# A change to a kernel

A Trainium2 kernel in Tile for eight cores. Each change is traced through the code before it is run; then its result is given, and at the end why.

## The inputs

From the reference program:

~~~python
kernel_name = 'mk_seq_postln_d1_jaxref_r8_f42381'
~~~

The reference program's inputs, by name, type and shape, before any split over the cores:

~~~text
L0_attn_hidden_states: bfloat16 [4, 512, 512]
L0_attn_wq: bfloat16 [512, 512]
L0_attn_bq: bfloat16 [512]
L0_attn_wk: bfloat16 [512, 512]
L0_attn_bk: bfloat16 [512]
L0_attn_wv: bfloat16 [512, 512]
L0_attn_bv: bfloat16 [512]
L0_attn_wl: bfloat16 [512, 512]
L0_attn_bl: bfloat16 [512]
L0_ffn_w1: bfloat16 [1376, 512]
L0_ffn_w2: bfloat16 [1376, 512]
L0_ffn_w3: bfloat16 [512, 1376]
~~~

## The kernel

This version passes the check below.

~~~python
import numpy as np
from concourse import mybir
from concourse.masks import make_identity
bf = mybir.dt.bfloat16
f32 = mybir.dt.float32
i16 = mybir.dt.int16
A = mybir.AluOpType
F = mybir.ActivationFunctionType
X = mybir.AxisListType.X
NF4 = np.array([-1.0, -0.6961928009986877, -0.5250730514526367, -0.39491748809814453,
                -0.28444138169288635, -0.18477343022823334, -0.09105003625154495, 0.0,
                0.07958029955625534, 0.16093020141124725, 0.24611230194568634,
                0.33791524171829224, 0.44070982933044434, 0.5626170039176941,
                0.7229568362236023, 1.0], dtype=np.float32)
BOUNDS = (NF4[:-1] + NF4[1:]) * np.float32(0.5)
KEY = 32767.0
GROUPS = [list(range(8))]
def _bf16(v):
    u = np.array(v, np.float32).view(np.uint32)
    u = (u + 0x7FFF + ((u >> 16) & 1)) & 0xFFFF0000
    return float(u.astype(np.uint32).view(np.float32))
def _steps():
    out = [None] * 15
    at = 0.0
    for k in range(7, 15):
        d = _bf16(float(NF4[k + 1]) - at)
        at += d
        out[k] = (float(BOUNDS[k]) * KEY, A.is_gt, d)
    at = 0.0
    for k in range(6, -1, -1):
        d = _bf16(float(NF4[k]) - at)
        at += d
        out[k] = (float(BOUNDS[k]) * KEY, A.is_le, d)
    return out
def input_shard_spec():
    a = ("core_a", "core_b", "hbm")
    return {
        "L0_attn_hidden_states": (("core_a", "core_b"), "hbm", None),
        "L0_ffn_w1": (None, a),
        "L0_ffn_w2": (None, a),
        "L0_ffn_w3": (a, None),
    }
def kernel(tc, ins, outs):
    nc = tc.nc
    V, S, P, T = nc.vector, nc.scalar, nc.gpsimd, nc.tensor
    x = ins["L0_attn_hidden_states"].rearrange("a s c -> (a s) c")
    w1, w2, w3 = ins["L0_ffn_w1"], ins["L0_ffn_w2"], ins["L0_ffn_w3"]
    out = outs[0].rearrange("a s c -> (a s) c")
    with tc.sbuf_pool(name="cst", bufs=1) as cst, tc.sbuf_pool(name="wk", bufs=2) as wk, \
            tc.sbuf_pool(name="stp", bufs=4) as stp, \
            tc.psum_pool(name="pd", bufs=3) as pd, tc.psum_pool(name="pq", bufs=1) as pq, \
            tc.psum_pool(name="ps", bufs=1) as ps:
        wa = cst.tile([128, 11, 2, 64], bf, name="wa")
        wb = cst.tile([128, 768], bf, name="wb")
        P.memset(wa[96:128, 10], 0.0)
        P.memset(wb[32:64, 640:768], 0.0)
        P.memset(wb[96:128, 640:768], 0.0)
        for i, w in enumerate((w1, w2)):
            nc.sync.dma_start(out=wa[:, 0:10, i, :], in_=w[0:1280, :].rearrange("(t p) c -> p t c", p=128))
            nc.scalar.dma_start(out=wa[0:96, 10, i, :], in_=w[1280:1376, :])
        w3f = w3.rearrange("d h -> (d h)").rearrange("(r f) -> r f", f=2752)
        nc.scalar.dma_start(out=wb[0:32, :], in_=w3f[:, 0:768])
        nc.scalar.dma_start(out=wb[32:64, 0:640], in_=w3f[:, 768:1408])
        nc.scalar.dma_start(out=wb[64:96, :], in_=w3f[:, 1344:2112])
        nc.scalar.dma_start(out=wb[96:128, 0:640], in_=w3f[:, 2112:2752])
        xT = cst.tile([128, 4, 256], bf, name="xT")
        nc.sync.dma_start_transpose(xT[:], x)
        xTp = cst.tile([128, 4, 2, 4, 32], bf, name="xTp")
        for n in range(4):
            P.tensor_copy(xTp[:, n], xT[:, n, :].rearrange("p (t j c) -> p t c j", t=2, c=4))
        wqkvT = []
        for n in ("q", "k", "v"):
            t = cst.tile([128, 4, 512], bf, name=f"w{n}T")
            nc.sync.dma_start_transpose(t[:], ins[f"L0_attn_w{n}"][:, :])
            wqkvT.append(t)
        xtok = cst.tile([128, 2, 512], bf, name="xtok")
        nc.sync.dma_start(out=xtok[:], in_=x.rearrange("(t p) c -> p t c", p=128))
        bias = cst.tile([128, 3, 512], bf, name="bias")
        P.memset(bias[:], 0.0)
        for i, n in enumerate(("q", "k", "v")):
            nc.sync.dma_start(out=bias[0:1, i, :], in_=ins[f"L0_attn_b{n}"].rearrange("(a n) -> a n", a=1))
        ident = cst.tile([128, 128], bf, name="ident")
        make_identity(nc, ident[:])
        one0 = cst.tile([128, 128], bf, name="one0")
        P.memset(one0[:], 0.0)
        P.memset(one0[0:1, :], 1.0)
        epsn = cst.tile([128, 2], f32, name="epsn")
        P.memset(epsn[:, 0:1], 1e-5)
        P.memset(epsn[:, 1:2], -0.5)
        qk = []
        for t in range(2):
            pair = []
            for n in range(2):
                z = cst.tile([128, 16, 32, 2], bf, name=f"qk{t}{n}")
                P.memset(z[:], 0.0)
                pair.append(z)
            qk.append(pair)
        v2 = []
        for t in range(2):
            z = cst.tile([128, 32, 18], bf, name=f"v2{t}")
            P.memset(z[:], 1.0)
            v2.append(z)
        steps = _steps()
        def keys(w, nblk, name):
            am = cst.tile([128, nblk], f32, name=f"am{name}")
            V.tensor_reduce(am[:], w, axis=X, op=A.max, apply_absolute_value=True)
            rc = cst.tile([128, nblk], f32, name=f"rc{name}")
            V.tensor_scalar(rc[:], am[:], 1.2e-38, None, op0=A.max)
            V.reciprocal(rc[:], rc[:])
            key = cst.tile([128, nblk, 64], i16, name=f"key{name}")
            V.scalar_tensor_tensor(key[:], w, KEY, rc[:].unsqueeze(2).broadcast_to([128, nblk, 64]),
                                   op0=A.mult, op1=A.mult)
            return am, key
        def dequant(w, nblk, name, banks):
            am, key = keys(w, nblk, name)
            kf = key[:].rearrange("p b c -> p (b c)")
            acc = [pd.tile([128, 512], f32, name=f"acc{name}{i}", tag="pd") for i in range(len(banks))]
            for n, (th, op, d) in enumerate(steps):
                s = stp.tile([128, nblk * 64], bf, name="step" + name)
                V.tensor_scalar(s[:], kf, th, d, op0=op, op1=A.mult)
                for i, (lo, hi) in enumerate(banks):
                    T.matmul(acc[i][:, 0:(hi - lo)], lhsT=ident[:], rhs=s[:, lo:hi], start=(n == 0), stop=(n == 14))
            dq = cst.tile([128, nblk, 64], bf, name=f"dq{name}")
            for i, (lo, hi) in enumerate(banks):
                b0, b1 = lo // 64, hi // 64
                V.tensor_tensor(out=dq[:, b0:b1, :], in0=acc[i][:, 0:(hi - lo)].rearrange("p (b c) -> p b c", c=64),
                                in1=am[:, b0:b1].unsqueeze(2).broadcast_to([128, b1 - b0, 64]), op=A.mult)
            return dq
        W12 = cst.tile([128, 8, 1376], bf, name="W12")
        W3T = cst.tile([128, 8, 11, 64], bf, name="W3T")
        dqa = dequant(wa[:].rearrange("p t w c -> p (t w) c"), 22, "a", [(0, 512), (512, 1024), (1024, 1408)])
        m12 = cst.tile([128, 1376], bf, name="m12")
        for c0, c1 in ((0, 4), (4, 8), (8, 11)):
            pt = pd.tile([128, 512], bf, name="pta", tag="pd")
            h0, h1 = 128 * c0, min(128 * c1, 1376)
            for t in range(c0, c1):
                k = 128 if t < 10 else 96
                T.transpose(pt[:, (t - c0) * 128:(t - c0) * 128 + k],
                            dqa[0:k, 2 * t:2 * t + 2, :].rearrange("p w c -> p (w c)"), ident[0:k, 0:k])
            S.copy(m12[:, h0:h1], pt[:, 0:h1 - h0])
        with tc.collective(replica_groups=GROUPS, shared_outs=[W12[:]], sems=1) as cc:
            inc = cc.remote_dma_broadcast_einops(W12[:], m12[:], remote_sem=cc.sems[0], repeat="R p f -> S p R f")
            cc.wait_inc(cc.sems[0], inc, acquire=[W12[:]])
        dqb = dequant(wb[:].rearrange("p (b c) -> p b c", c=64), 12, "b", [(0, 512), (512, 768)])
        db = dqb[:].rearrange("p b c -> p (b c)")
        m3 = cst.tile([128, 11, 64], bf, name="m3")
        P.memset(m3[96:128, 10, :], 0.0)
        m3v = m3[:].rearrange("p t (r b) -> p t b r", b=2)
        for b in range(2):
            pt = pd.tile([128, 512], bf, name="ptb", tag="pd")
            for xx in range(6):
                lo = xx * 128 + 32 * b
                m = min(128, 768 - lo)
                T.transpose(pt[0:m, xx * 64:(xx + 1) * 64], db[64 * b:64 * b + 64, lo:lo + m],
                            ident[64 * b:64 * b + 64, 64 * b:64 * b + 64])
            if b == 1:
                T.transpose(pt[96:128, 384:448], db[64:128, 0:32], ident[64:128, 64:128])
            pv = pt[:, 0:384].rearrange("p (x a r) -> p x a r", a=2, r=32)
            if b == 0:
                S.copy(m3v[:, 0:6, 0, :], pv[:, :, 0, :])
            else:
                S.copy(m3v[:, 0:5, 1, :], pv[:, 0:5, 0, :])
                S.copy(m3v[0:96, 5, 1, :], pv[0:96, 5, 0, :])
                S.copy(m3v[96:128, 5, 1, :], pt[96:128, 416:448])
            S.copy(m3v[:, 6:10, b, :], pv[:, 0:4, 1, :])
            S.copy(m3v[0:96, 10, b, :], pv[0:96, 4, 1, :])
        with tc.collective(replica_groups=GROUPS, shared_outs=[W3T[:]], sems=1) as cc:
            inc = cc.remote_dma_broadcast_einops(W3T[:].rearrange("p r t d -> p r (t d)"),
                                                 m3[:].rearrange("p t d -> p (t d)"),
                                                 remote_sem=cc.sems[0], repeat="R p f -> S p R f")
            cc.wait_inc(cc.sems[0], inc, acquire=[W3T[:]])
        x1s = []
        x1T = cst.tile([128, 8, 256], bf, name="x1T")
        def layernorm(r, o):
            st = wk.tile([128, 6], f32, name="st")
            V.bn_stats(st[:], r)
            mv = wk.tile([128, 2], f32, name="mv")
            V.bn_aggr(mv[:], st[:])
            rs = wk.tile([128, 1], f32, name="rs")
            P.tensor_tensor(out=rs[:], in0=mv[:, 1:2], in1=epsn[:, 0:1], op=A.add)
            P.tensor_tensor(out=rs[:], in0=rs[:], in1=epsn[:, 1:2], op=A.pow)
            V.tensor_scalar(o, r, mv[:, 0:1], rs[:], op0=A.subtract, op1=A.mult)
        for t in range(2):
            tok = slice(128 * t, 128 * t + 128)
            nat = xT[:, :, tok]
            prm = xTp[:, :, t].rearrange("p n c j -> p n (c j)")
            sc = []
            for n in range(3):
                pp = pq.tile([128, 512], f32, name="pqkv", tag="pq")
                for c in range(4):
                    T.matmul(pp[:], lhsT=nat[:, c] if n < 2 else prm[:, c], rhs=wqkvT[n][:, c, :],
                             start=(c == 0), stop=False)
                T.matmul(pp[:], lhsT=one0[:], rhs=bias[:, n, :], start=False, stop=True)
                if n < 2:
                    S.copy(qk[t][n][:, :, 0:16, :].rearrange("p a d b -> p a b d"),
                           pp[:].rearrange("p (a b d) -> p a b d", a=16, b=2))
                    z = wk.tile([128, 32, 32], bf, name=f"qkT{n}")
                    V.transpose(z[:].rearrange("p j h -> p (j h)").bitcast(f32).rearrange("p (j a) -> p a j", a=16),
                                qk[t][n][:].rearrange("p a d b -> p (a d b)").bitcast(f32).rearrange("p (a d) -> p a d", a=16))
                    sc.append(z)
                else:
                    vt = wk.tile([128, 512], bf, name="vt")
                    S.copy(vt[:], pp[:])
                    V.transpose(v2[t][:].rearrange("p j d -> p (j d)").bitcast(f32).rearrange("p (j d) -> p d j", d=9)[:, 0:8, :],
                                vt[:].bitcast(f32).rearrange("p (t d) -> p d t", d=8))
            qT, kT = sc
            big = ps.tile([128, 4, 512], f32, name="big", tag="ps")
            for m in range(8):
                for c in range(4):
                    for g in range(4):
                        gs = slice(32 * g, 32 * g + 32)
                        T.matmul(big[32 * c:32 * c + 32, g, 32 * m:32 * m + 32], lhsT=qT[gs, 4 * m + c, :],
                                 rhs=kT[gs, 4 * m + c, :], start=True, stop=True)
            sv = big[:, :, 0:256].rearrange("p g (m t) -> p g m t", t=32)
            mx = wk.tile([128, 4, 8], f32, name="mx")
            V.tensor_reduce(mx[:], sv, axis=X, op=A.max)
            df = wk.tile([128, 32, 32], f32, name="df")
            V.tensor_tensor(out=df[:].rearrange("p (g m) t -> p g m t", g=4), in0=sv,
                            in1=mx[:].unsqueeze(3).broadcast_to([128, 4, 8, 32]), op=A.subtract)
            pr = wk.tile([128, 16, 32, 2], bf, name="pr")
            S.activation(pr[:].rearrange("p a t b -> p a b t"), df[:].rearrange("p (a b) t -> p a b t", b=2),
                         F.Exp, scale=0.25)
            pT = wk.tile([128, 16, 32, 2], bf, name="pT")
            V.transpose(pT[:].rearrange("p a t b -> p (a t b)").bitcast(f32),
                        pr[:].rearrange("p a t b -> p (a t b)").bitcast(f32))
            for g in range(4):
                for m in range(8):
                    for c in range(4):
                        cs = slice(32 * c, 32 * c + 32)
                        j = 8 * g + m
                        T.matmul(big[32 * g:32 * g + 32, c, 256 + 17 * m:256 + 17 * m + 17], lhsT=pT[cs, j // 2, :, j % 2],
                                 rhs=v2[t][cs, j, 0:17], start=True, stop=True)
            cv = big[:, :, 256:392].rearrange("p c (m d) -> p c m d", d=17)
            rc = wk.tile([128, 4, 8], f32, name="rcs")
            V.reciprocal(rc[:], cv[:, :, :, 16])
            cn = wk.tile([128, 8, 4, 16], bf, name="cn")
            V.tensor_tensor(out=cn[:].rearrange("p m c d -> p c m d"), in0=cv[:, :, :, 0:16],
                            in1=rc[:].unsqueeze(3).broadcast_to([128, 4, 8, 16]), op=A.mult)
            ct = wk.tile([128, 512], bf, name="ct")
            V.transpose(ct[:].bitcast(f32).rearrange("p (h d) -> p d h", d=8),
                        cn[:].rearrange("p m c d -> p (m c d)").bitcast(f32).rearrange("p (j d) -> p d j", d=8))
            r = wk.tile([128, 512], f32, name="res")
            V.tensor_tensor(out=r[:], in0=ct[:], in1=xtok[:, t, :], op=A.add)
            x1 = cst.tile([128, 512], bf, name=f"x1{t}")
            layernorm(r[:], x1[:])
            x1s.append(x1)
            pt = pd.tile([128, 8, 128], bf, name="ptx", tag="pd")
            xd = wk.tile([128, 8, 2, 64], bf, name="xd")
            S.copy(xd[:], x1[:].rearrange("p (r c) -> p r c", c=64).unsqueeze(2).broadcast_to([128, 8, 2, 64]))
            for q in range(8):
                T.transpose(pt[:, q, :], xd[:, q].rearrange("p a c -> p (a c)"), ident[:])
            V.tensor_copy(x1T[:, :, tok], pt[:])
        po = [pd.tile([128, 512], f32, name=f"po{t}", tag="pd") for t in range(2)]
        for pi in range(6):
            tiles = [h for h in (2 * pi, 2 * pi + 1) if h < 11]
            gu = ps.tile([128, 4, 512], f32, name="gu", tag="ps")
            pg = gu[:, 2 * (pi % 2)]
            pu = gu[:, 2 * (pi % 2) + 1]
            n = len(tiles)
            mm = 128 if n == 2 else 96
            for i, h in enumerate(tiles):
                m = 128 if h < 10 else 96
                for q in range(8):
                    T.matmul(pg[0:m, 256 * i:256 * i + 256], lhsT=W12[0:64, q, 128 * h:128 * h + m], rhs=x1T[0:64, q, :],
                             start=(q == 0), stop=(q == 7))
                    T.matmul(pu[0:m, 256 * i:256 * i + 256], lhsT=W12[64:128, q, 128 * h:128 * h + m], rhs=x1T[64:128, q, :],
                             start=(q == 0), stop=(q == 7))
            sg = wk.tile([128, 512], bf, name="sg")
            S.activation(sg[0:mm, 0:256 * n], pg[0:mm, 0:256 * n], F.Silu)
            hT = wk.tile([128, 512], bf, name="hT")
            V.tensor_tensor(out=hT[0:mm, 0:256 * n], in0=sg[0:mm, 0:256 * n], in1=pu[0:mm, 0:256 * n], op=A.mult)
            for i, h in enumerate(tiles):
                m = 128 if h < 10 else 96
                for t in range(2):
                    T.matmul(po[t][:], lhsT=hT[0:m, 256 * i + 128 * t:256 * i + 128 * t + 128], rhs=W3T[0:m, :, h, :],
                             start=(h == 0), stop=(h == 10))
        every = cst.tile([128, 8, 2, 512], bf, name="every")
        ov = out.rearrange("(r t p) c -> p r t c", p=128, t=2)
        with tc.collective(replica_groups=GROUPS, shared_outs=[every[:]], sems=2) as cc:
            for t in range(2):
                r = wk.tile([128, 512], f32, name="res")
                V.tensor_tensor(out=r[:], in0=po[t][:], in1=x1s[t][:], op=A.add)
                y = wk.tile([128, 512], bf, name="y")
                layernorm(r[:], y[:])
                inc = cc.remote_dma_broadcast_einops(every[:, :, t, :], y[:], remote_sem=cc.sems[t], repeat="R p f -> S p R f")
            for t in range(2):
                cc.wait_inc(cc.sems[t], inc, acquire=[every[:, :, t, :]])
        for t in range(2):
            nc.sync.dma_start(out=ov[:, :, t, :], in_=every[:, :, t, :])
~~~

## The check

Each version is built for the chip and then run in the instruction-level simulator with its race detector on. The run must end, and the outputs must be finite and agree with the reference within bounds. A version can fail by a data race, a semaphore race, a deadlock, NaN or inf, wrong values, a read of memory that it has not written, or a refusal by the build. The simulator fills memory that was never written with NaN and refuses most reads of bytes that still belong to an earlier tile. Tile gives a tile its slot at its first write; tiles of one tag take their slots in the order in which the code first writes them, while other ready work may be reordered; a deadlock over slots is found when the kernel is built.

## Change 1, to the kernel above

~~~diff
--- before.py
+++ after.py
@@ -15,6 +15,8 @@
 BOUNDS = (NF4[:-1] + NF4[1:]) * np.float32(0.5)
 KEY = 32767.0
 GROUPS = [list(range(8))]
+ACT_A = (2, 5, 9, 12)
+ACT_B = (1, 4, 7, 9, 11, 13)
 def _bf16(v):
     u = np.array(v, np.float32).view(np.uint32)
     u = (u + 0x7FFF + ((u >> 16) & 1)) & 0xFFFF0000
@@ -42,248 +44,425 @@
     }
 def kernel(tc, ins, outs):
     nc = tc.nc
+    E = mybir.EngineType
+    with tc.sbuf_pool(name="cst", bufs=1) as cst, tc.sbuf_pool(name="wk", bufs=2) as wk, \
+            tc.sbuf_pool(name="stp", bufs=6) as stp, tc.psum_pool(name="pp", bufs=1) as pp, \
+            tc.manual_schedule(engines={E.PE, E.Activation, E.DVE, E.Pool, E.SP}):
+        _body(tc, ins, outs, cst, wk, stp, pp)
+def _body(tc, ins, outs, cst, wk, stp, pp):
+    nc = tc.nc
     V, S, P, T = nc.vector, nc.scalar, nc.gpsimd, nc.tensor
     x = ins["L0_attn_hidden_states"].rearrange("a s c -> (a s) c")
     w1, w2, w3 = ins["L0_ffn_w1"], ins["L0_ffn_w2"], ins["L0_ffn_w3"]
     out = outs[0].rearrange("a s c -> (a s) c")
-    with tc.sbuf_pool(name="cst", bufs=1) as cst, tc.sbuf_pool(name="wk", bufs=2) as wk, \
-            tc.sbuf_pool(name="stp", bufs=4) as stp, \
-            tc.psum_pool(name="pd", bufs=3) as pd, tc.psum_pool(name="pq", bufs=1) as pq, \
-            tc.psum_pool(name="ps", bufs=1) as ps:
-        wa = cst.tile([128, 11, 2, 64], bf, name="wa")
-        wb = cst.tile([128, 768], bf, name="wb")
-        P.memset(wa[96:128, 10], 0.0)
-        P.memset(wb[32:64, 640:768], 0.0)
-        P.memset(wb[96:128, 640:768], 0.0)
-        for i, w in enumerate((w1, w2)):
-            nc.sync.dma_start(out=wa[:, 0:10, i, :], in_=w[0:1280, :].rearrange("(t p) c -> p t c", p=128))
-            nc.scalar.dma_start(out=wa[0:96, 10, i, :], in_=w[1280:1376, :])
-        w3f = w3.rearrange("d h -> (d h)").rearrange("(r f) -> r f", f=2752)
-        nc.scalar.dma_start(out=wb[0:32, :], in_=w3f[:, 0:768])
-        nc.scalar.dma_start(out=wb[32:64, 0:640], in_=w3f[:, 768:1408])
-        nc.scalar.dma_start(out=wb[64:96, :], in_=w3f[:, 1344:2112])
-        nc.scalar.dma_start(out=wb[96:128, 0:640], in_=w3f[:, 2112:2752])
-        xT = cst.tile([128, 4, 256], bf, name="xT")
-        nc.sync.dma_start_transpose(xT[:], x)
-        xTp = cst.tile([128, 4, 2, 4, 32], bf, name="xTp")
-        for n in range(4):
-            P.tensor_copy(xTp[:, n], xT[:, n, :].rearrange("p (t j c) -> p t c j", t=2, c=4))
-        wqkvT = []
-        for n in ("q", "k", "v"):
-            t = cst.tile([128, 4, 512], bf, name=f"w{n}T")
-            nc.sync.dma_start_transpose(t[:], ins[f"L0_attn_w{n}"][:, :])
-            wqkvT.append(t)
-        xtok = cst.tile([128, 2, 512], bf, name="xtok")
-        nc.sync.dma_start(out=xtok[:], in_=x.rearrange("(t p) c -> p t c", p=128))
-        bias = cst.tile([128, 3, 512], bf, name="bias")
-        P.memset(bias[:], 0.0)
-        for i, n in enumerate(("q", "k", "v")):
-            nc.sync.dma_start(out=bias[0:1, i, :], in_=ins[f"L0_attn_b{n}"].rearrange("(a n) -> a n", a=1))
-        ident = cst.tile([128, 128], bf, name="ident")
-        make_identity(nc, ident[:])
-        one0 = cst.tile([128, 128], bf, name="one0")
-        P.memset(one0[:], 0.0)
-        P.memset(one0[0:1, :], 1.0)
-        epsn = cst.tile([128, 2], f32, name="epsn")
-        P.memset(epsn[:, 0:1], 1e-5)
-        P.memset(epsn[:, 1:2], -0.5)
-        qk = []
-        for t in range(2):
-            pair = []
-            for n in range(2):
-                z = cst.tile([128, 16, 32, 2], bf, name=f"qk{t}{n}")
-                P.memset(z[:], 0.0)
-                pair.append(z)
-            qk.append(pair)
-        v2 = []
-        for t in range(2):
-            z = cst.tile([128, 32, 18], bf, name=f"v2{t}")
-            P.memset(z[:], 1.0)
-            v2.append(z)
-        steps = _steps()
-        def keys(w, nblk, name):
-            am = cst.tile([128, nblk], f32, name=f"am{name}")
-            V.tensor_reduce(am[:], w, axis=X, op=A.max, apply_absolute_value=True)
-            rc = cst.tile([128, nblk], f32, name=f"rc{name}")
-            V.tensor_scalar(rc[:], am[:], 1.2e-38, None, op0=A.max)
-            V.reciprocal(rc[:], rc[:])
-            key = cst.tile([128, nblk, 64], i16, name=f"key{name}")
-            V.scalar_tensor_tensor(key[:], w, KEY, rc[:].unsqueeze(2).broadcast_to([128, nblk, 64]),
-                                   op0=A.mult, op1=A.mult)
-            return am, key
-        def dequant(w, nblk, name, banks):
-            am, key = keys(w, nblk, name)
-            kf = key[:].rearrange("p b c -> p (b c)")
-            acc = [pd.tile([128, 512], f32, name=f"acc{name}{i}", tag="pd") for i in range(len(banks))]
-            for n, (th, op, d) in enumerate(steps):
-                s = stp.tile([128, nblk * 64], bf, name="step" + name)
-                V.tensor_scalar(s[:], kf, th, d, op0=op, op1=A.mult)
-                for i, (lo, hi) in enumerate(banks):
-                    T.matmul(acc[i][:, 0:(hi - lo)], lhsT=ident[:], rhs=s[:, lo:hi], start=(n == 0), stop=(n == 14))
-            dq = cst.tile([128, nblk, 64], bf, name=f"dq{name}")
-            for i, (lo, hi) in enumerate(banks):
-                b0, b1 = lo // 64, hi // 64
-                V.tensor_tensor(out=dq[:, b0:b1, :], in0=acc[i][:, 0:(hi - lo)].rearrange("p (b c) -> p b c", c=64),
-                                in1=am[:, b0:b1].unsqueeze(2).broadcast_to([128, b1 - b0, 64]), op=A.mult)
-            return dq
-        W12 = cst.tile([128, 8, 1376], bf, name="W12")
-        W3T = cst.tile([128, 8, 11, 64], bf, name="W3T")
-        dqa = dequant(wa[:].rearrange("p t w c -> p (t w) c"), 22, "a", [(0, 512), (512, 1024), (1024, 1408)])
-        m12 = cst.tile([128, 1376], bf, name="m12")
-        for c0, c1 in ((0, 4), (4, 8), (8, 11)):
-            pt = pd.tile([128, 512], bf, name="pta", tag="pd")
-            h0, h1 = 128 * c0, min(128 * c1, 1376)
-            for t in range(c0, c1):
-                k = 128 if t < 10 else 96
-                T.transpose(pt[:, (t - c0) * 128:(t - c0) * 128 + k],
-                            dqa[0:k, 2 * t:2 * t + 2, :].rearrange("p w c -> p (w c)"), ident[0:k, 0:k])
-            S.copy(m12[:, h0:h1], pt[:, 0:h1 - h0])
-        with tc.collective(replica_groups=GROUPS, shared_outs=[W12[:]], sems=1) as cc:
-            inc = cc.remote_dma_broadcast_einops(W12[:], m12[:], remote_sem=cc.sems[0], repeat="R p f -> S p R f")
-            cc.wait_inc(cc.sems[0], inc, acquire=[W12[:]])
-        dqb = dequant(wb[:].rearrange("p (b c) -> p b c", c=64), 12, "b", [(0, 512), (512, 768)])
-        db = dqb[:].rearrange("p b c -> p (b c)")
-        m3 = cst.tile([128, 11, 64], bf, name="m3")
-        P.memset(m3[96:128, 10, :], 0.0)
-        m3v = m3[:].rearrange("p t (r b) -> p t b r", b=2)
-        for b in range(2):
-            pt = pd.tile([128, 512], bf, name="ptb", tag="pd")
-            for xx in range(6):
-                lo = xx * 128 + 32 * b
-                m = min(128, 768 - lo)
-                T.transpose(pt[0:m, xx * 64:(xx + 1) * 64], db[64 * b:64 * b + 64, lo:lo + m],
-                            ident[64 * b:64 * b + 64, 64 * b:64 * b + 64])
-            if b == 1:
-                T.transpose(pt[96:128, 384:448], db[64:128, 0:32], ident[64:128, 64:128])
-            pv = pt[:, 0:384].rearrange("p (x a r) -> p x a r", a=2, r=32)
-            if b == 0:
-                S.copy(m3v[:, 0:6, 0, :], pv[:, :, 0, :])
+    steps = _steps()
+    def banks(b, n, name, dt=f32):
+        return pp.tile([128, n, 512 if dt == f32 else 1024], dt, name=name, offset=2048 * b)
+    wa = cst.tile([128, 2, 11, 64], bf, name="wa")
+    for i, w in enumerate((w1, w2)):
+        nc.sync.dma_start(out=wa[0:96, i, :, :], in_=w[0:1056, :].rearrange("(p t) c -> p t c", t=11))
+        nc.scalar.dma_start(out=wa[96:128, i, 0:10, :], in_=w[1056:1376, :].rearrange("(p t) c -> p t c", t=10))
+    xT = cst.tile([128, 4, 256], bf, name="xT")
+    nc.sync.dma_start_transpose(xT[:], x)
+    wqkvT = []
+    for n in ("q", "k", "v"):
+        t = cst.tile([128, 4, 512], bf, name=f"w{n}T")
+        nc.sync.dma_start_transpose(t[:], ins[f"L0_attn_w{n}"][:, :])
+        wqkvT.append(t)
+    bias = cst.tile([1, 3, 512], bf, name="bias")
+    for i, n in enumerate(("q", "k", "v")):
+        nc.scalar.dma_start(out=bias[0:1, i, :], in_=ins[f"L0_attn_b{n}"].rearrange("(a n) -> a n", a=1))
+    wb = cst.tile([128, 26, 32], bf, name="wb")
+    V.memset(wb[:], 0.0)
+    w3f = w3.rearrange("d h -> (d h)").rearrange("(r f) -> r f", f=2752)
+    wbf = wb[:].rearrange("p b c -> p (b c)")
+    nc.scalar.dma_start(out=wbf[0:32, 32:800], in_=w3f[:, 0:768])
+    nc.scalar.dma_start(out=wbf[32:64, 0:832], in_=w3f[:, 1344:2176])
+    nc.scalar.dma_start(out=wbf[64:96, 32:672], in_=w3f[:, 768:1408])
+    nc.scalar.dma_start(out=wbf[96:128, 0:640], in_=w3f[:, 2112:2752])
+    xtok = cst.tile([128, 2, 512], bf, name="xtok")
+    nc.sync.dma_start(out=xtok[:], in_=x.rearrange("(t p) c -> p t c", p=128))
+    warm = cst.tile([128, 1], f32, name="warm")
+    V.memset(warm[:], 0.0)
+    S.activation(warm[:], warm[:], F.Exp)
+    ident = cst.tile([128, 128], bf, name="ident")
+    make_identity(nc, ident[:])
+    P.memset(wa[96:128, :, 10, :], 0.0)
+    one0 = cst.tile([1, 128], bf, name="one0")
+    V.memset(one0[:], 1.0)
+    ones = cst.tile([128, 128], bf, name="ones")
+    V.memset(ones[:], 1.0)
+    nhalf = cst.tile([128, 1], f32, name="nhalf")
+    V.memset(nhalf[:], -0.5)
+    thr = cst.tile([128, 15], f32, name="thr")
+    scaled = {}
+    for k in sorted(set(ACT_A) | set(ACT_B)):
+        V.memset(thr[:, k:k + 1], -steps[k][0])
+        scaled[k] = cst.tile([128, 128], bf, name=f"sc{k}")
+        V.tensor_scalar(scaled[k][:], ident[:], abs(steps[k][2]) * 0.5, None, op0=A.mult)
+    basis = {}
+    for name, ks in (("a", ACT_A), ("b", ACT_B)):
+        base = sum(steps[k][2] * 0.5 for k in ks)
+        hi = _bf16(base)
+        lo = _bf16(base - hi)
+        basis[name] = []
+        for n, v in enumerate((hi, lo)):
+            if v != 0.0:
+                z = cst.tile([128, 128], bf, name=f"base{name}{n}")
+                V.tensor_scalar(z[:], ident[:], v, None, op0=A.mult)
+                basis[name].append(z)
+    qk = []
+    for t in range(2):
+        pair = []
+        for n in range(2):
+            z = cst.tile([128, 16, 32, 2], bf, name=f"qk{t}{n}")
+            P.memset(z[:].rearrange("p a d b -> p a (d b)")[:, :, 32:64], 0.0)
+            pair.append(z)
+        qk.append(pair)
+    v2 = []
+    for t in range(2):
+        z = cst.tile([128, 32, 18], bf, name=f"v2{t}")
+        P.memset(z[:, :, 16:18], 1.0)
+        v2.append(z)
+    class Dequant:
+        def __init__(self, name, keyf, width, act, matmuls, pool):
+            self.name, self.keyf, self.width, self.mm, self.pool = name, keyf, width, matmuls, pool
+            self.dve = [k for k in range(15) if k not in act]
+            self.act = list(act)
+            self.left = len(basis[name]) + 15
+            self.n = 0
+        def _acc(self, src, eye):
+            self.mm(src, eye, self.n == 0, self.n == self.left - 1)
+            self.n += 1
+        def base(self):
+            for z in basis[self.name]:
+                self._acc(None, z)
+        def step(self, n=1):
+            for _ in range(n):
+                k = self.dve.pop(0)
+                th, op, d = steps[k]
+                src = self.pool.tile([128, self.width], bf, name="step" + self.name)
+                V.tensor_scalar(src[:], self.keyf, th, d, op0=op, op1=A.mult)
+                self._acc(src, ident)
+        def sign(self):
+            k = self.act.pop(0)
+            src = self.pool.tile([128, self.width], bf, name="step" + self.name)
+            S.activation(src[:], self.keyf, F.Sign, bias=thr[:, k:k + 1])
+            return lambda: self._acc(src, scaled[k])
+    W12 = cst.tile([128, 8, 1376], bf, name="W12")
+    W3T = cst.tile([128, 8, 11, 64], bf, name="W3T")
+    every = cst.tile([128, 8, 2, 512], bf, name="every")
+    ama = cst.tile([128, 11, 2], bf, name="ama")
+    keya = cst.tile([128, 11, 2, 64], i16, name="keya")
+    amrep = cst.tile([128, 11, 2, 64], bf, name="amrep")
+    rca = cst.tile([128, 11, 2], f32, name="rca")
+    for w in range(2):
+        V.tensor_reduce(ama[:, :, w], wa[:, w], axis=X, op=A.max, apply_absolute_value=True)
+        V.tensor_scalar(rca[:, :, w], ama[:, :, w], 1.2e-38, None, op0=A.max)
+        V.reciprocal(rca[:, :, w], rca[:, :, w])
+    for w in range(2):
+        V.scalar_tensor_tensor(keya[:, :, w, :], wa[:, w], KEY, rca[:, :, w].unsqueeze(2).broadcast_to([128, 11, 64]),
+                               op0=A.mult, op1=A.mult)
+    xTp = cst.tile([128, 4, 2, 4, 32], bf, name="xTp")
+    P.tensor_copy(amrep[:].rearrange("p t w c -> p (t w) c"),
+                  ama[:].rearrange("p t w -> p (t w)").unsqueeze(2).broadcast_to([128, 22, 64]))
+    for n in range(4):
+        P.tensor_copy(xTp[:, n], xT[:, n, :].rearrange("p (t j c) -> p t c j", t=2, c=4))
+    D = banks(0, 4, "Da")
+    def mm_a(src, eye, start, stop):
+        for t in range(11):
+            for i in range(4):
+                p = slice(32 * i, 32 * i + 32)
+                T.matmul(D[:, i, 32 * t:32 * t + 32], lhsT=ones[p, :] if src is None else src[p, 128 * t:128 * t + 128],
+                         rhs=eye[p, p], start=start and t == 0, stop=stop, skip_group_check=True)
+    x1s, x1T = [None, None], cst.tile([128, 2, 8, 128], bf, name="x1T")
+    def layernorm(r, o):
+        st = wk.tile([128, 6], f32, name="st")
+        V.bn_stats(st[:], r)
+        mv = wk.tile([128, 2], f32, name="mv")
+        V.bn_aggr(mv[:], st[:])
+        ve = wk.tile([128, 1], f32, name="ve")
+        V.tensor_scalar(ve[:], mv[:, 1:2], 1e-5, None, op0=A.add)
+        rs = wk.tile([128, 1], f32, name="rs")
+        P.tensor_tensor(out=rs[:], in0=ve[:], in1=nhalf[:], op=A.pow)
+        return lambda: V.tensor_scalar(o, r, mv[:, 0:1], rs[:], op0=A.subtract, op1=A.mult)
+    class Attention:
+        def __init__(self, t, qb):
+            self.t, self.qb, self.qkT = t, qb, [None, None]
+        def proj(self, n):
+            t = self.t
+            ps = banks(self.qb[n], 1, f"pqkv{t}{n}")[:, 0]
+            for c in range(4):
+                l = xT[:, c, 128 * t:128 * t + 128] if n < 2 else xTp[:, c, t].rearrange("p c j -> p (c j)")
+                T.matmul(ps, lhsT=l, rhs=wqkvT[n][:, c, :], start=(c == 0), stop=False)
+            T.matmul(ps, lhsT=one0[:], rhs=bias[:, n, :], start=False, stop=True)
+            self.ps = ps
+        def evict(self, n):
+            t, ps = self.t, self.ps
+            if n < 2:
+                S.copy(qk[t][n][:, :, 0:16, :].rearrange("p a d b -> p a b d"),
+                       ps.rearrange("p (a b d) -> p a b d", a=16, b=2))
             else:
-                S.copy(m3v[:, 0:5, 1, :], pv[:, 0:5, 0, :])
-                S.copy(m3v[0:96, 5, 1, :], pv[0:96, 5, 0, :])
-                S.copy(m3v[96:128, 5, 1, :], pt[96:128, 416:448])
-            S.copy(m3v[:, 6:10, b, :], pv[:, 0:4, 1, :])
-            S.copy(m3v[0:96, 10, b, :], pv[0:96, 4, 1, :])
-        with tc.collective(replica_groups=GROUPS, shared_outs=[W3T[:]], sems=1) as cc:
-            inc = cc.remote_dma_broadcast_einops(W3T[:].rearrange("p r t d -> p r (t d)"),
-                                                 m3[:].rearrange("p t d -> p (t d)"),
-                                                 remote_sem=cc.sems[0], repeat="R p f -> S p R f")
-            cc.wait_inc(cc.sems[0], inc, acquire=[W3T[:]])
-        x1s = []
-        x1T = cst.tile([128, 8, 256], bf, name="x1T")
-        def layernorm(r, o):
-            st = wk.tile([128, 6], f32, name="st")
-            V.bn_stats(st[:], r)
-            mv = wk.tile([128, 2], f32, name="mv")
-            V.bn_aggr(mv[:], st[:])
-            rs = wk.tile([128, 1], f32, name="rs")
-            P.tensor_tensor(out=rs[:], in0=mv[:, 1:2], in1=epsn[:, 0:1], op=A.add)
-            P.tensor_tensor(out=rs[:], in0=rs[:], in1=epsn[:, 1:2], op=A.pow)
-            V.tensor_scalar(o, r, mv[:, 0:1], rs[:], op0=A.subtract, op1=A.mult)
-        for t in range(2):
-            tok = slice(128 * t, 128 * t + 128)
-            nat = xT[:, :, tok]
-            prm = xTp[:, :, t].rearrange("p n c j -> p n (c j)")
-            sc = []
-            for n in range(3):
-                pp = pq.tile([128, 512], f32, name="pqkv", tag="pq")
-                for c in range(4):
-                    T.matmul(pp[:], lhsT=nat[:, c] if n < 2 else prm[:, c], rhs=wqkvT[n][:, c, :],
-                             start=(c == 0), stop=False)
-                T.matmul(pp[:], lhsT=one0[:], rhs=bias[:, n, :], start=False, stop=True)
-                if n < 2:
-                    S.copy(qk[t][n][:, :, 0:16, :].rearrange("p a d b -> p a b d"),
-                           pp[:].rearrange("p (a b d) -> p a b d", a=16, b=2))
-                    z = wk.tile([128, 32, 32], bf, name=f"qkT{n}")
-                    V.transpose(z[:].rearrange("p j h -> p (j h)").bitcast(f32).rearrange("p (j a) -> p a j", a=16),
-                                qk[t][n][:].rearrange("p a d b -> p (a d b)").bitcast(f32).rearrange("p (a d) -> p a d", a=16))
-                    sc.append(z)
-                else:
-                    vt = wk.tile([128, 512], bf, name="vt")
-                    S.copy(vt[:], pp[:])
-                    V.transpose(v2[t][:].rearrange("p j d -> p (j d)").bitcast(f32).rearrange("p (j d) -> p d j", d=9)[:, 0:8, :],
-                                vt[:].bitcast(f32).rearrange("p (t d) -> p d t", d=8))
-            qT, kT = sc
-            big = ps.tile([128, 4, 512], f32, name="big", tag="ps")
+                self.vt = wk.tile([128, 512], bf, name="vt")
+                S.copy(self.vt[:], ps)
+        def turn(self, n):
+            t = self.t
+            if n < 2:
+                z = wk.tile([128, 32, 32], bf, name=f"qkT{n}")
+                V.transpose(z[:].rearrange("p j h -> p (j h)").bitcast(f32).rearrange("p (j a) -> p a j", a=16),
+                            qk[t][n][:].rearrange("p a d b -> p (a d b)").bitcast(f32).rearrange("p (a d) -> p a d", a=16))
+                self.qkT[n] = z
+            else:
+                V.transpose(v2[t][:].rearrange("p j d -> p (j d)").bitcast(f32).rearrange("p (j d) -> p d j", d=9)[:, 0:8, :],
+                            self.vt[:].bitcast(f32).rearrange("p (t d) -> p d t", d=8))
+        def scores(self, b):
+            self.big = big = banks(b, 4, f"big{self.t}")
+            qT, kT = self.qkT
             for m in range(8):
                 for c in range(4):
                     for g in range(4):
                         gs = slice(32 * g, 32 * g + 32)
                         T.matmul(big[32 * c:32 * c + 32, g, 32 * m:32 * m + 32], lhsT=qT[gs, 4 * m + c, :],
-                                 rhs=kT[gs, 4 * m + c, :], start=True, stop=True)
-            sv = big[:, :, 0:256].rearrange("p g (m t) -> p g m t", t=32)
-            mx = wk.tile([128, 4, 8], f32, name="mx")
-            V.tensor_reduce(mx[:], sv, axis=X, op=A.max)
-            df = wk.tile([128, 32, 32], f32, name="df")
-            V.tensor_tensor(out=df[:].rearrange("p (g m) t -> p g m t", g=4), in0=sv,
-                            in1=mx[:].unsqueeze(3).broadcast_to([128, 4, 8, 32]), op=A.subtract)
-            pr = wk.tile([128, 16, 32, 2], bf, name="pr")
-            S.activation(pr[:].rearrange("p a t b -> p a b t"), df[:].rearrange("p (a b) t -> p a b t", b=2),
-                         F.Exp, scale=0.25)
-            pT = wk.tile([128, 16, 32, 2], bf, name="pT")
-            V.transpose(pT[:].rearrange("p a t b -> p (a t b)").bitcast(f32),
-                        pr[:].rearrange("p a t b -> p (a t b)").bitcast(f32))
+                                 rhs=kT[gs, 4 * m + c, :], start=(m == 0), stop=False, skip_group_check=True)
+            self.sv = big[:, :, 0:256].rearrange("p g (m t) -> p g m t", t=32)
+        def rowmax(self):
+            self.mx = wk.tile([128, 4, 8], bf, name="mx")
+            V.tensor_reduce(self.mx[:], self.sv, axis=X, op=A.max, negate=True)
+        def submax(self):
             for g in range(4):
-                for m in range(8):
+                T.matmul(self.sv[:, g], lhsT=ident[:], rhs=self.mx[:, g, :].unsqueeze(2).broadcast_to([128, 8, 32]),
+                         start=False, stop=True, skip_group_check=True)
+        def exp(self):
+            self.pr = wk.tile([128, 16, 32, 2], bf, name="pr")
+            S.activation(self.pr[:].rearrange("p (g a) t b -> p g a b t", g=4),
+                         self.sv.rearrange("p g (a b) t -> p g a b t", b=2), F.Exp, scale=0.25)
+        def turn_p(self):
+            self.pT = wk.tile([128, 16, 32, 2], bf, name="pT")
+            V.transpose(self.pT[:].rearrange("p a t b -> p (a t b)").bitcast(f32),
+                        self.pr[:].rearrange("p a t b -> p (a t b)").bitcast(f32))
+        def context(self):
+            for m in range(8):
+                for g in range(4):
                     for c in range(4):
                         cs = slice(32 * c, 32 * c + 32)
                         j = 8 * g + m
-                        T.matmul(big[32 * g:32 * g + 32, c, 256 + 17 * m:256 + 17 * m + 17], lhsT=pT[cs, j // 2, :, j % 2],
-                                 rhs=v2[t][cs, j, 0:17], start=True, stop=True)
-            cv = big[:, :, 256:392].rearrange("p c (m d) -> p c m d", d=17)
+                        T.matmul(self.big[32 * g:32 * g + 32, c, 256 + 17 * m:256 + 17 * m + 17],
+                                 lhsT=self.pT[cs, j // 2, :, j % 2], rhs=v2[self.t][cs, j, 0:17],
+                                 start=True, stop=True, skip_group_check=True)
+        def normalize(self):
+            cv = self.big[:, :, 256:392].rearrange("p c (m d) -> p c m d", d=17)
             rc = wk.tile([128, 4, 8], f32, name="rcs")
             V.reciprocal(rc[:], cv[:, :, :, 16])
             cn = wk.tile([128, 8, 4, 16], bf, name="cn")
             V.tensor_tensor(out=cn[:].rearrange("p m c d -> p c m d"), in0=cv[:, :, :, 0:16],
                             in1=rc[:].unsqueeze(3).broadcast_to([128, 4, 8, 16]), op=A.mult)
-            ct = wk.tile([128, 512], bf, name="ct")
-            V.transpose(ct[:].bitcast(f32).rearrange("p (h d) -> p d h", d=8),
+            self.ct = wk.tile([128, 512], bf, name="ct")
+            V.transpose(self.ct[:].bitcast(f32).rearrange("p (h d) -> p d h", d=8),
                         cn[:].rearrange("p m c d -> p (m c d)").bitcast(f32).rearrange("p (j d) -> p d j", d=8))
-            r = wk.tile([128, 512], f32, name="res")
-            V.tensor_tensor(out=r[:], in0=ct[:], in1=xtok[:, t, :], op=A.add)
-            x1 = cst.tile([128, 512], bf, name=f"x1{t}")
-            layernorm(r[:], x1[:])
-            x1s.append(x1)
-            pt = pd.tile([128, 8, 128], bf, name="ptx", tag="pd")
-            xd = wk.tile([128, 8, 2, 64], bf, name="xd")
-            S.copy(xd[:], x1[:].rearrange("p (r c) -> p r c", c=64).unsqueeze(2).broadcast_to([128, 8, 2, 64]))
+        def residual(self, b):
+            t = self.t
+            self.r = banks(b, 1, f"res{t}")[:, 0]
+            T.matmul(self.r, lhsT=ident[:], rhs=xtok[:, t, :], start=True, stop=False)
+            T.matmul(self.r, lhsT=ident[:], rhs=self.ct[:], start=False, stop=True)
+        def norm(self):
+            x1s[self.t] = cst.tile([128, 512], bf, name=f"x1{self.t}")
+            self.fin = layernorm(self.r, x1s[self.t][:])
+        def turn_x(self, b):
+            t = self.t
+            self.pt = banks(b, 1, f"ptx{t}", bf)[:, 0].rearrange("p (q k) -> p q k", q=8)
             for q in range(8):
-                T.transpose(pt[:, q, :], xd[:, q].rearrange("p a c -> p (a c)"), ident[:])
-            V.tensor_copy(x1T[:, :, tok], pt[:])
-        po = [pd.tile([128, 512], f32, name=f"po{t}", tag="pd") for t in range(2)]
-        for pi in range(6):
-            tiles = [h for h in (2 * pi, 2 * pi + 1) if h < 11]
-            gu = ps.tile([128, 4, 512], f32, name="gu", tag="ps")
-            pg = gu[:, 2 * (pi % 2)]
-            pu = gu[:, 2 * (pi % 2) + 1]
-            n = len(tiles)
-            mm = 128 if n == 2 else 96
-            for i, h in enumerate(tiles):
-                m = 128 if h < 10 else 96
-                for q in range(8):
-                    T.matmul(pg[0:m, 256 * i:256 * i + 256], lhsT=W12[0:64, q, 128 * h:128 * h + m], rhs=x1T[0:64, q, :],
+                for u in range(2):
+                    T.transpose(self.pt[64 * u:64 * u + 64, q, :], x1s[t][:, 64 * q:64 * q + 64], ident[:])
+            S.copy(x1T[:, t], self.pt)
+    hTs = [cst.tile([128, 11, 128], bf, name=f"hT{t}") for t in range(2)]
+    HT = ((0, 4), (4, 8), (8, 11))
+    def up_mm(t, n, b):
+        h0, h1 = HT[n]
+        gu = banks(b, 2, f"gu{t}{n}")
+        for h in range(h0, h1):
+            m = 128 if h < 10 else 96
+            cols = slice(128 * (h - h0), 128 * (h - h0) + 128)
+            for q in range(8):
+                for u in range(2):
+                    us = slice(64 * u, 64 * u + 64)
+                    T.matmul(gu[0:m, u, cols], lhsT=W12[us, q, 128 * h:128 * h + m], rhs=x1T[us, t, q, :],
                              start=(q == 0), stop=(q == 7))
-                    T.matmul(pu[0:m, 256 * i:256 * i + 256], lhsT=W12[64:128, q, 128 * h:128 * h + m], rhs=x1T[64:128, q, :],
-                             start=(q == 0), stop=(q == 7))
+        return gu
+    def up_act(t, n, gu):
+        h0, h1 = HT[n]
+        for a, b2, m in ((h0, h1, 128),) if h1 < 11 else ((h0, 10, 128), (10, 11, 96)):
+            cs = slice(128 * (a - h0), 128 * (b2 - h0))
             sg = wk.tile([128, 512], bf, name="sg")
-            S.activation(sg[0:mm, 0:256 * n], pg[0:mm, 0:256 * n], F.Silu)
-            hT = wk.tile([128, 512], bf, name="hT")
-            V.tensor_tensor(out=hT[0:mm, 0:256 * n], in0=sg[0:mm, 0:256 * n], in1=pu[0:mm, 0:256 * n], op=A.mult)
-            for i, h in enumerate(tiles):
-                m = 128 if h < 10 else 96
-                for t in range(2):
-                    T.matmul(po[t][:], lhsT=hT[0:m, 256 * i + 128 * t:256 * i + 128 * t + 128], rhs=W3T[0:m, :, h, :],
-                             start=(h == 0), stop=(h == 10))
-        every = cst.tile([128, 8, 2, 512], bf, name="every")
-        ov = out.rearrange("(r t p) c -> p r t c", p=128, t=2)
-        with tc.collective(replica_groups=GROUPS, shared_outs=[every[:]], sems=2) as cc:
-            for t in range(2):
-                r = wk.tile([128, 512], f32, name="res")
-                V.tensor_tensor(out=r[:], in0=po[t][:], in1=x1s[t][:], op=A.add)
-                y = wk.tile([128, 512], bf, name="y")
-                layernorm(r[:], y[:])
-                inc = cc.remote_dma_broadcast_einops(every[:, :, t, :], y[:], remote_sem=cc.sems[t], repeat="R p f -> S p R f")
-            for t in range(2):
-                cc.wait_inc(cc.sems[t], inc, acquire=[every[:, :, t, :]])
-        for t in range(2):
-            nc.sync.dma_start(out=ov[:, :, t, :], in_=every[:, :, t, :])
+            S.activation(sg[0:m, cs], gu[0:m, 0, cs], F.Silu)
+            V.tensor_tensor(out=hTs[t][0:m, a:b2, :].rearrange("p h k -> p (h k)"), in0=sg[0:m, cs],
+                            in1=gu[0:m, 1, cs], op=A.mult)
+    def down(t, b):
+        po = banks(b, 1, f"po{t}")[:, 0]
+        T.matmul(po, lhsT=ident[:], rhs=x1s[t][:], start=True, stop=False)
+        for h in range(11):
+            m = 128 if h < 10 else 96
+            T.matmul(po, lhsT=hTs[t][0:m, h, :], rhs=W3T[0:m, :, h, :], start=False, stop=(h == 10))
+        y = wk.tile([128, 512], bf, name="y")
+        layernorm(po, y[:])()
+        return y
+    qa = Dequant("a", keya[:].rearrange("p t w c -> p (t w c)"), 1408, ACT_A, mm_a, stp)
+    a0, a1 = Attention(0, (4, 5, 4)), Attention(1, (2, 3, 2))
+    qa.base()
+    s = qa.sign()
+    qa.step(2)
+    a0.proj(0)
+    qa.step(2)
+    s()
+    s = qa.sign()
+    a0.evict(0)
+    ptm = banks(6, 2, "ptm", bf)
+    for t in range(11):
+        T.transpose(ptm[:, t // 8, 128 * (t % 8):128 * (t % 8) + 128],
+                    amrep[:, t].rearrange("p w c -> p (w c)"), ident[:])
+    amT = cst.tile([128, 11, 128], bf, name="amT")
+    S.copy(amT[:].rearrange("p t q -> p (t q)"), ptm[:].rearrange("p b w -> p (b w)")[:, 0:1408])
+    qa.step(2)
+    a0.proj(1)
+    s()
+    s = qa.sign()
+    a0.evict(1)
+    qa.step(2)
+    s()
+    s = qa.sign()
+    qa.step(3)
+    a0.proj(2)
+    a0.turn(0)
+    a0.evict(2)
+    with tc.collective(replica_groups=GROUPS, shared_outs=[W12[:], W3T[:], every[:]], sems=5) as cc:
+        def broadcast(dst, src, n):
+            inc = cc.remote_dma_broadcast_einops(dst, src, remote_sem=cc.sems[n], repeat="R p f -> S p R f")
+            return lambda: cc.wait_inc(cc.sems[n], inc, acquire=[dst])
+        halves = cst.tile([128, 26], bf, name="halves")
+        V.tensor_reduce(halves[:], wb[:], axis=X, op=A.max, apply_absolute_value=True)
+        a0.turn(1)
+        amb = cst.tile([128, 26], bf, name="amb")
+        V.memset(amb[:], 0.0)
+        for i in range(4):
+            p = slice(32 * i, 32 * i + 32)
+            o, n = (1, 12) if i % 2 == 0 else (0, 13)
+            hv = halves[p, o:o + 2 * n].rearrange("p (k j) -> p k j", j=2)
+            V.tensor_tensor(out=amb[p, o:o + 2 * n].rearrange("p (k j) -> p k j", j=2),
+                            in0=hv[:, :, 0].unsqueeze(2).broadcast_to([32, n, 2]),
+                            in1=hv[:, :, 1].unsqueeze(2).broadcast_to([32, n, 2]), op=A.max)
+        rcb = cst.tile([128, 26], f32, name="rcb")
+        V.tensor_scalar(rcb[:], amb[:], 1.2e-38, None, op0=A.max)
+        V.reciprocal(rcb[:], rcb[:])
+        a0.scores(4)
+        s()
+        m12 = cst.tile([128, 1376], bf, name="m12")
+        def scale_a(i0, i1):
+            nt = 11 if i1 < 4 else 10
+            h = 352 * i0
+            V.tensor_tensor(out=m12[:, h:h + (i1 - i0) * 32 * nt].rearrange("p (i q u) -> p i u q", i=i1 - i0, u=nt),
+                            in0=D[:, i0:i1, 0:32 * nt].rearrange("p i (u q) -> p i u q", q=32),
+                            in1=amT[:, 0:nt, 32 * i0:32 * i1].rearrange("p u (i q) -> p i u q", q=32), op=A.mult)
+        scale_a(0, 2)
+        g0 = broadcast(W12[:, :, 0:704], m12[:, 0:704], 0)
+        scale_a(2, 3)
+        scale_a(3, 4)
+        g1 = broadcast(W12[:, :, 704:1376], m12[:, 704:1376], 1)
+        g0()
+        g1()
+        keyb = cst.tile([128, 26, 32], i16, name="keyb")
+        V.scalar_tensor_tensor(keyb[:], wb[:], KEY, rcb[:].unsqueeze(2).broadcast_to([128, 26, 32]),
+                               op0=A.mult, op1=A.mult)
+        amrb = cst.tile([128, 26, 32], bf, name="amrb")
+        P.tensor_copy(amrb[:], amb[:].unsqueeze(2).broadcast_to([128, 26, 32]))
+        D3 = banks(0, 2, "Db")
+        WIN = [(0, n) for n in range(6)] + [(1, n) for n in range(5)]
+        def mm_b(src, eye, start, stop):
+            for n in range(6):
+                for a in range(2):
+                    if (a, n) in WIN:
+                        p = slice(64 * a, 64 * a + 64)
+                        T.matmul(D3[:, a, 64 * n:64 * n + 64],
+                                 lhsT=ones[p, :] if src is None else src[p, 32 + 128 * n:160 + 128 * n],
+                                 rhs=eye[p, p], start=start and n == 0, stop=stop, skip_group_check=True)
+        qb = Dequant("b", keyb[:].rearrange("p b c -> p (b c)"), 832, ACT_B, mm_b, stp)
+        a0.turn(2)
+        a0.rowmax()
+        sb = qb.sign()
+        a0.submax()
+        a1.proj(0)
+        a0.exp()
+        a1.evict(0)
+        qb.base()
+        qb.step(2)
+        sb()
+        a1.proj(1)
+        a0.turn_p()
+        sb = qb.sign()
+        a0.context()
+        a1.evict(1)
+        qb.step(1)
+        a1.turn(0)
+        sb()
+        sb = qb.sign()
+        a1.proj(2)
+        a0.normalize()
+        a1.evict(2)
+        a0.residual(3)
+        qb.step(2)
+        a1.turn(1)
+        sb()
+        sb = qb.sign()
+        a0.norm()
+        qb.step(1)
+        a1.scores(4)
+        a0.fin()
+        a0.turn_x(2)
+        a1.turn(2)
+        a1.rowmax()
+        sb()
+        sb = qb.sign()
+        qb.step(3)
+        a1.submax()
+        a1.exp()
+        sb()
+        sb = qb.sign()
+        pmb = banks(3, 1, "pmb", bf)[:, 0, 0:704].rearrange("p (n d) -> p n d", d=64)
+        amTb = cst.tile([128, 11, 64], bf, name="amTb")
+        amv = amrb[:].rearrange("p b c -> p (b c)")
+        for k, (a, n) in enumerate(WIN):
+            p = slice(64 * a, 64 * a + 64)
+            T.transpose(pmb[:, k, :], amv[p, 32 + 128 * n:160 + 128 * n], ident[p, p])
+        S.copy(amTb[:], pmb)
+        a1.turn_p()
+        a1.context()
+        sb()
+        m3 = cst.tile([128, 11, 64], bf, name="m3")
+        for a, (k0, k1) in enumerate(((0, 6), (6, 11))):
+            V.tensor_tensor(out=m3[:, k0:k1, :].rearrange("p k (r b) -> p k b r", b=2),
+                            in0=D3[:, a, 0:64 * (k1 - k0)].rearrange("p (k b r) -> p k b r", b=2, r=32),
+                            in1=amTb[:, k0:k1, :].rearrange("p k (b r) -> p k b r", b=2), op=A.mult)
+        g3 = broadcast(W3T[:].rearrange("p r t d -> p r (t d)"), m3[:].rearrange("p t d -> p (t d)"), 2)
+        g3()
+        a1.normalize()
+        a1.residual(3)
+        a1.norm()
+        u0 = up_mm(0, 0, 0)
+        a1.fin()
+        a1.turn_x(2)
+        u1 = up_mm(0, 1, 4)
+        up_act(0, 0, u0)
+        u2 = up_mm(0, 2, 6)
+        up_act(0, 1, u1)
+        up_act(0, 2, u2)
+        u0 = up_mm(1, 0, 0)
+        y0 = down(0, 2)
+        broadcast(every[:, :, 0, :], y0[:], 3)()
+        up_act(1, 0, u0)
+        u1 = up_mm(1, 1, 4)
+        up_act(1, 1, u1)
+        u2 = up_mm(1, 2, 6)
+        up_act(1, 2, u2)
+        y1 = down(1, 3)
+        broadcast(every[:, :, 1, :], y1[:], 4)()
+    ov = out.rearrange("(r t p) c -> p r t c", p=128, t=2)
+    for t in range(2):
+        nc.sync.dma_start(out=ov[:, :, t, :], in_=every[:, :, t, :])
~~~

### Trace

1. The hunks, in order.
   - Constants: `ACT_A` and `ACT_B` name the quantizer steps moved to ScalarE `Sign`.
   - `kernel`: `manual_schedule` on five engines, one PSUM pool `pp`, hand offsets `2048 * b`, `stp` with 6 buffers.
   - Loads: `wa` becomes [128,2,11,64] with rows `(p t)`; `wb` becomes [128,26,32]; `bias` and `one0` shrink to one partition.
   - New tiles: `ones`, `thr`, `scaled`, `basis`, `amrep`, `amT`, `amrb`, `amTb`.
   - `Dequant`: identity matmuls now transpose into `D` (banks 0-3) and `D3` (banks 0-1).
   - `Attention` is cut into stages; the max is subtracted by a matmul.
   - FFN per token half; one collective with 5 semaphores and slice broadcasts.

2. Counts of `Dequant`. `ACT_A` has 4, so DVE has 11: steps 2+2+2+2+3 = 11, with four `qa.sign()`. `ACT_B` has 6, so DVE has 9: 2+1+2+1+3 = 9, with six `qb.sign()`, each `sb()` called once. `left = len(basis)+15` is reached on the last call. At most one sign tile and three step tiles are open between a sign and its matmul, against 6 slots. This closes.

3. Sign arithmetic. For k >= 7, d·[key>th] = d/2 + (d/2)·sign. For k < 7, d is negative and d·[key<=th] = d/2 + (|d|/2)·sign. `scaled` holds |d|/2 and `basis` the sum of d/2 as hi+lo. `ones` against diag(v) gives v everywhere. Values agree.

4. `wa` indexing. Partition p < 96 holds rows 11p+t; p >= 96 holds 1056+10(p-96)+t, with t=10 zeroed by `P.memset(wa[96:128, :, 10, :], 0.0)`. `mm_a` puts row (32i+q, t) at `D[:, i, 32t+q]`. `scale_a(0,2)` writes 0..704, `scale_a(2,3)` 704..1056, `scale_a(3,4)` 1056..1376 with nt=10. The broadcast slices 0:704 and 704:1376 match.

5. `wb` indexing. Window (0,n) reads columns 32+128n: partitions 0-31 give flat 128n, partitions 32-63 give 1344+32+128n = 1376+128n, the second w3 row. Window (1,n): 768+128n and 2112+32+128n = 2144+128n = 1376+768+128n. Block maxima are joined in pairs from offset 1 or 0, and 1344 = 21·64, 2112 = 33·64. Uncovered columns are zero from `V.memset(wb[:], 0.0)`. No unwritten read arises.

6. Does `start and t == 0` lose data? The first matmul clears the written-bits of bank i; t=1..10 of that first pass find clear bits and overwrite, later passes add, as the Trainium skill's PSUM page states. `scores` has `start=(m == 0)` per bank g and quadrant c, so the same holds. `submax` then adds onto set bits of columns 0:256. `context` starts clear bits after `exp` has read the data, and its groups are single matmuls. Fine.

7. Reuse of banks by offset.
   - 4: `pqkv00`, then `pqkv02` after `evict(0)`, then `big0` on 4-7 after `ptm` (6-7) is copied.
   - 2 and 3: `D` until `scale_a`, then `a1.proj`; bank 3 takes `res0` after `a1.evict(1)`, then `pmb` after `a0.fin`, then `res1`, then `po1`.
   - 0-1: `D`, `D3`, `gu00`, `gu10`.
   Each next writer follows the last reader in program order and shares bytes that Tile tracks. No cycle shows in the engine orders.

8. Collective. The waits `g0()`, `g1()`, `g3()` and those for `every` use a separate semaphore 0..4, each with one broadcast. All cores run the same order, so a wait on one core is fed by broadcasts already issued on the others. No shared count.

9. Operands. `exp` uses 4 free dims at most; `mx` as a broadcast bf16 moving operand has N=256; `halves[p, ...]` inputs start in the same quadrant; GpSimd touches only SBUF. The K=1 bias matmul uses rows 0-31, which overlap the full-height tile before it, so it is not a disjoint row tile.

10. Row tiles against banks, place by place. The Trainium skill's PSUM page says different row tiles may not access one bank at the same time, and that software must separate them.
   - `mm_a`: rows 32i go to bank i. `mm_b`: rows 64a go to bank a. `scores`: rows 32g to bank g. `context`: rows 32c to bank c. `up_mm`: rows 64u to bank u. `turn_x`: full rows, column tiles 0 and 64, allowed.
   - `pmb = banks(3, 1, "pmb", bf)[:, 0, 0:704]` is a single bank. The loop does `p = slice(64 * a, 64 * a + 64)` and `T.transpose(pmb[:, k, :], amv[p, ...], ident[p, p])`. Trips k=0..5 have a=0: rows 0-63, bytes 0..768 of bank 3. Trips k=6..10 have a=1: rows 64-127, bytes 768..1408 of the same bank.

11. Does anything order k=5 before k=6? Both are TensorE transposes, K=64, M=128, writing all four quadrants of bank 3. Their inputs `amrb` and `ident` are long ready, and no instruction of another engine stands between. Tile gives two TensorE instructions queue order only, stated to be enough except across row tiles. The TensorE page has matmuls on different row groups running concurrently, starts about 4 ns apart. So k=6 can write bank 3 while k=5 is still writing. In the replaced code, `ptb` was a separate tile for each `b`, hence a separate bank for each row half; that separation is gone.

12. Could different columns or partition quadrants excuse it? The columns differ, but the collision is per bank and quadrant, whatever the address; both write partitions 0-127. The suspicion stands.

13. Weighing. Values, counts, bank reuse and semaphores close. The one open place is the transition from a=0 to a=1 in `pmb`: two unordered TensorE writes from different row tiles into one bank, on every run. What remains uncertain is whether the check reports it; the forecast is a PSUM bank conflict.

Verdict before the run: it fails with a data race (chance of passing: 36 in 100).

### Result

The version failed with a data race.

~~~text
concourse.bass_interp.WorkerRaceCondition: Worker process crashed during simulation: 8 (exit code 1)
Worker 8 raised bass_rust.PsumBankConflict: PSUM bank conflict (core 7): PE WRITE(pmb_1695) and the earlier PE WRITE(pmb_1695) both use PSUM bank 3, partitions 0-31, and nothing orders them: the earlier instruction is PE instruction #2674 and engine PE is only synchronized with PE instructions through #2544. PSUM collision: two Tensor Engine matmuls from different row tiles (stationary operands at SBUF partitions 0 and 64, tiling mode 64x128) write the same PSUM bank quadrant (partitions 0-127 and 0-127) without ordering. The PE array runs different row tiles of one tiling mode concurrently; o [cut]
Prior Instruction I-1702 :  PE Matmult out=[dt.bfloat16@pmb_1695_set+320:[[1024, 128], [1, 64]]] in=[dt.bfloat16@ident_136_set:[[128, 64], [1, 64]], dt.bfloat16@amrb_1146_set+672:[[832, 64], [1, 128]]] start_tensor_calc=True stop_tensor_calc=True is_transpose=True tile_size=(64, 128) tile_position=(0, 0) ldweights=False  layer=timed_kernel
Current Instruction I-1703 :  PE Matmult out=[dt.bfloat16@pmb_1695_set+384:[[1024, 128], [1, 64]]] in=[dt.bfloat16@ident_136_set+8256:[[128, 64], [1, 64]], dt.bfloat16@amrb_1146_set+53280:[[832, 64], [1, 128]]] start_tensor_calc=True stop_tensor_calc=True is_transpose=True tile_size=(64, 128) tile_position=(64, 0) ldweights=False  layer=timed_kernel
Prior Instruction Traceback:
File "kernel.py", line 51, in kernel
_body(tc, ins, outs, cst, wk, stp, pp)
File "kernel.py", line 433, in _body
T.transpose(pmb[:, k, :], amv[p, 32 + 128 * n:160 + 128 * n], ident[p, p])
~~~

## Trying a fix

Steps 10 and 11 found it: I-1702 is `pmb` trip k=5 (+320, row 0), I-1703 trip k=6 (+384, row 64), both TensorE writes to bank 3 in mode 64x128, PE synchronized only through #2544. The other row-tiled loops already separate banks. Each half needs its own bank; bank 2 is idle between `ptx0` and `ptx1`.

~~~diff
--- before.py
+++ after.py
@@ -426,11 +426,12 @@
         sb()
         sb = qb.sign()
-        pmb = banks(3, 1, "pmb", bf)[:, 0, 0:704].rearrange("p (n d) -> p n d", d=64)
+        pmb = banks(2, 2, "pmb", bf)
         amTb = cst.tile([128, 11, 64], bf, name="amTb")
         amv = amrb[:].rearrange("p b c -> p (b c)")
-        for k, (a, n) in enumerate(WIN):
+        for a, n in WIN:
             p = slice(64 * a, 64 * a + 64)
-            T.transpose(pmb[:, k, :], amv[p, 32 + 128 * n:160 + 128 * n], ident[p, p])
-        S.copy(amTb[:], pmb)
+            T.transpose(pmb[:, a, 64 * n:64 * n + 64], amv[p, 32 + 128 * n:160 + 128 * n], ident[p, p])
+        for a, (k0, k1) in enumerate(((0, 6), (6, 11))):
+            S.copy(amTb[:, k0:k1, :].rearrange("p k d -> p (k d)"), pmb[:, a, 0:64 * (k1 - k0)])
         a1.turn_p()
         a1.context()
~~~

Row half 0 now writes bank 2 and row half 64 bank 3, so no bank takes both. The tile waits for the copy out of `ptx0` and the reads of `res0`, both issued earlier; `res1` and `ptx1` wait for the new copies. Six and five blocks fill `amTb` exactly as before. PSUM stays at eight banks. The remaining risk is a fault in the second attention half, the FFN or the output values, which the first run never reached. Chance of passing: 77 in 100.

The patched version passed the check.

The pass confirms that separate banks for the two row halves remove the reported pair, and no further fault showed; the patched version was not run on a chip. The patch cures the fault. It gives up the single `amTb` copy, and bank 2's reuse now orders `pmb` between `ptx0` and `ptx1`. The forecast's "second attention half" that "the first run never reached" is partly false: the `a1` projections, scores and `submax` precede the failing transposes on TensorE.

## Why change 1 failed

The deciding rule stands in the Trainium skill's PSUM page: different row tiles may not write one bank quadrant at the same time, even at different columns. Before the change, each `b` had its own `ptb` tile and so its own bank.

The hazard is not the simulator's alone: the page reports error 1004 for such matmul pairs at four or more fp32 columns. The pair here is two bf16 transposes of 64 columns each.

The trace in hindsight. The trace's forecast was right for the real cause, through steps 10 and 11.

Step 2 is false: "three step tiles are open between a sign and its matmul". After the first `qa.sign()` come `qa.step(2)` and `qa.step(2)` before `s()`, so four; with the sign tile that makes 5 of 6 slots, and the conclusion holds.

Step 8 is false: "a wait on one core is fed by broadcasts already issued on the others". `wait_inc` here only declares a count; later accesses to the acquired slice wait.

Step 13's doubt whether the check reports the pair is settled. The semaphore closure of step 8 and the bank reuse of step 7 are supported by the patched version, which changes only the banks of `pmb` and its copy.

To carry over. When small-K transposes or matmuls from different start partitions are packed into one PSUM tile, check whether different row tiles write the same bank and partition quadrant. If they do, in one tiling mode, give each its own bank or put a real wait or an explicit drain between their writes; disjoint columns and queue order do not separate them.
